# A change to a kernel

A Trainium2 kernel in Tile for eight cores. Each change is traced through the code before it is run; then its result is given, and at the end why.

## The inputs

From the reference program:

~~~python
kernel_name = 'mk_adj_resnorm_d1_adj_r2_c4870f'
_drawn_inputs = setup_float32
def setup_float32(seed: int=0):
    np.random.seed(seed)
    _w = jnp.asarray
    def _rec_inputs():
        import jax
        import jax.numpy as jnp
        _gk = jax.random.key(0)
        x = -0.001547 + 1.001 * jax.random.normal(jax.random.fold_in(_gk, 1), (1354, 64), jnp.float32)
        _w = (1.0 + jnp.arange(1354, dtype=jnp.float32)) ** (-0.5)
        _w = _w / _w.mean()
        _pij = jnp.clip(0.0118168 * _w[:, None] * _w[None, :], 0.0, 1.0)
        _a = jax.random.uniform(jax.random.fold_in(_gk, 2), (1354, 1354)) < _pij
        _a = jnp.logical_or(_a, jnp.eye(1354, dtype=bool))
        _af = _a.astype(jnp.float32)
        _af = _af * jax.random.uniform(jax.random.fold_in(_gk, 3), (1354, 1354), jnp.float32, 0.05, 1)
        adj = _af
        return (x, adj)
    x, adj = _rec_inputs()
    def _L0_gnn_setup():
        import jax, jax.numpy as jnp
        import numpy as np
        def _laplacian(A):
            d = jnp.sum(A, axis=-1)
            dinv = 1.0 / jnp.sqrt(d)
            return A * dinv[:, None] * dinv[None, :]
        def _poly(A, theta):
            t = jax.nn.sigmoid(theta)
            N = A.shape[-1]
            P = jnp.eye(N, dtype=A.dtype)
            seg = P
            for i in range(theta.shape[0]):
                seg = seg @ A
                P = P + seg * t[i]
            return P
        key = jax.random.key(0)
        k1, k2, k3, k4 = jax.random.split(key, 4)
        N, DIN, DOUT, K_CHEB = (2048, 64, 64, 2)
        return {'x': jax.random.normal(k1, (N, DIN), dtype=jnp.float32), 'A': jax.random.uniform(k2, (N, N), dtype=jnp.float32), 'theta': jax.random.normal(k3, (K_CHEB,), dtype=jnp.float32), 'W': jax.random.normal(k4, (DOUT, DIN), dtype=jnp.float32) / np.float32(np.sqrt(DIN)), 'b': jnp.zeros((DOUT,), dtype=jnp.float32), 'k': 4}
    _L0_gnn_all = _L0_gnn_setup()
    _L0_gnn_in = {k: v for k, v in _L0_gnn_all.items() if k in ('theta', 'W', 'b')}
    del _L0_gnn_all
    return {'x': x, 'adj': adj, 'L0_gnn_theta': _L0_gnn_in['theta'], 'L0_gnn_W': _L0_gnn_in['W'], 'L0_gnn_b': _L0_gnn_in['b']}
def setup_float32(seed=0):
    import zlib
    import numpy as np
    out = dict(_drawn_inputs(seed))
    spreads = {'L0_gnn_b': (0.0, 0.1)}
    factors = {'L0_gnn_theta': 64.0}
    for name, (base, spread) in spreads.items():
        noise = np.random.default_rng([zlib.crc32(name.encode()), seed]).standard_normal(out[name].shape)
        drawn = base * np.exp(spread * noise) if base else spread * noise
        out[name] = jnp.asarray(drawn.astype(out[name].dtype))
    for name, factor in factors.items():
        out[name] = (out[name] * factor).astype(out[name].dtype)
    return out
def setup_inputs():
    return {k: jnp.asarray(v).astype(jnp.bfloat16) for k, v in setup_float32(0).items()}
~~~

## The kernel

This version passes the check below.

~~~python
import numpy as np
import concourse.bass as bass
from concourse import mybir
BF = mybir.dt.bfloat16
F32 = mybir.dt.float32
ALU = mybir.AluOpType
ACTF = mybir.ActivationFunctionType
ET = mybir.EngineType
N = 1354
R = 176
NT = 11
NB = 11
HB = (80, 96)
HO = (0, 80)
def bank(b):
    return (b // 2, b % 2) if b < 8 else ((4, 0), (5, 0), (4, 1))[b - 8]
def col(t):
    return 2 * t if t < 5 else 2 * (t - 5) + 1
CH = [(0, 256), (256, 512), (512, 768), (768, 1024), (1024, 1280), (1280, N)]
def input_shard_spec():
    return {}
def kernel(tc, ins, outs):
    nc = tc.nc
    x, A, theta, W, bias, out = (
        ins["x"], ins["adj"], ins["L0_gnn_theta"], ins["L0_gnn_W"], ins["L0_gnn_b"], outs[0],
    )
    G8 = [list(range(8))]
    sync = mybir.DependencyInfo(mybir.DependencyClass.Sync, mybir.DependencyReason.DATA)
    tab = np.zeros((8, 128, 16), np.float32)
    for r in range(8):
        for m in range(16):
            tab[r, 16 * r + m, m] = 1.0
    tabd = nc.inline_tensor(tab.reshape(1024, 16), name="rank_rows")
    pid = nc.sync.partition_id()
    apid = nc.scalar.partition_id()
    with tc.sbuf_pool(name="sb", bufs=1) as sb, tc.psum_pool(name="ps", bufs=2) as pp, tc.psum_pool(name="pT", bufs=1) as pT:
        def ps(shape, dt=F32):
            return pp.tile(shape, dt, tag="ps", name="ps")
        def st(shape, dt, name):
            return sb.tile(shape, dt, name=name)
        Aa = st([128, NT, N], BF, "Aa")
        own = st([96, 2, 8 * R], BF, "own")
        AT = st([128, NT, R], BF, "AT")
        L = st([128, NT, R], BF, "L")
        E = st([128, 16], F32, "E")
        junk = st([96, 2, N], BF, "junk")
        ident = st([128, 128], BF, "ident")
        idf = st([128, 128], F32, "idf")
        zz = st([128, 2 * R], BF, "zz")
        xj = st([128, 10, 64], BF, "xj")
        xl = st([74, 64], BF, "xl")
        xT = st([64, NB, 128], BF, "xT")
        wm = st([64, 1], F32, "wm")
        xW = st([128, NB, 64], BF, "xW")
        Wt = st([64, 64], BF, "Wt")
        WT = st([64, 64], BF, "WT")
        xo = st([96, 2, 64], BF, "xo")
        bb = st([96, 64], BF, "bb")
        xb = st([96, 2, 64], F32, "xb")
        xbm = st([96, 2], F32, "xbm")
        th = st([128, 2], BF, "th")
        tt = st([128, 2], F32, "tt")
        eps = st([96, 1], F32, "eps")
        warm = st([96, 1], F32, "warm")
        sg = [st([128, 2, R], BF, f"sg{i}") for i in range(2)]
        Gh = [st([128, 2, R], BF, f"Gh{i}") for i in range(2)]
        xWh = st([128, 3, 64], BF, "xWh")
        Gt = [st([128, 2, R], F32, f"G{i}") for i in range(6)]
        St = [st([128, 2, R], BF, f"S{i}") for i in range(6)]
        dk = st([128, 12], F32, "dk")
        sel = st([36, 12], BF, "sel")
        dinv = st([128, 12], F32, "dinv")
        lk = st([128, 12], F32, "lk")
        dt0 = st([128, 12], F32, "dt0")
        u0 = st([128, 12, 2], BF, "u0")
        yk = st([128, 24], F32, "yk")
        ys = st([128, 12], F32, "ys")
        u = st([128, 12], F32, "u")
        u1 = st([128, 12, 2], BF, "u1")
        yo = st([96, 4], F32, "yo")
        wo = st([96, 2], F32, "wo")
        res = st([96, 2, 64], BF, "res")
        every = st([88, 16, 64], BF, "every")
        dp = st([96, 2, 2], F32, "dp")
        dsum = st([96, 2], F32, "dsum")
        sdo = st([96, 2], F32, "sdo")
        co = st([96, 2], F32, "co")
        cj = st([128, 12], F32, "cj")
        e = st([128, 12], F32, "e")
        ic3 = st([128, 3, 12], BF, "ic3")
        icS = st([36, 128], BF, "icS")
        icT = st([36, 12, 128], BF, "icT")
        t8 = st([96, 2, 8], F32, "t8")
        top = st([96, 2, 6, 8], F32, "top")
        with tc.collective(replica_groups=G8, shared_outs=[dk[:], yk[:], cj[:], every[:]], sems=5) as cc, \
                tc.manual_schedule(engines={ET.PE, ET.Activation, ET.DVE, ET.SP, ET.Pool}):
            s_d, s_y, s_w, s_o, s_p = cc.sems
            nc.vector.memset(eps[:], 1e-5)
            nc.scalar.dma_start(out=th[:], in_=theta[:].partition_broadcast(128))
            nc.scalar.activation(warm[:], eps[:], ACTF.Sigmoid)
            def own_rows(dst, src, eng1, r1):
                v = src[0:1280, :].rearrange("(b m) j -> b m j", m=128)
                ra = nc.s_assert_within(pid * 16 + 1280 - ((pid + 3) >> 3) * 48, 0, 1344,
                                        skip_runtime_bounds_check_because="16 * rank + 1280, 48 less from rank 5 on")
                rb = nc.s_assert_within((pid & 3) * 16 + 1290, 0, 1348,
                                        skip_runtime_bounds_check_because="16 * (rank mod 4) + 1290")
                nc.sync.dma_start(out=dst[0:80, 0], in_=v[0:5, bass.ds(pid * 16, 16), :])
                eng1.dma_start(out=dst[0:80, 1], in_=v[5:10, bass.ds(r1 * 16, 16), :])
                nc.sync.dma_start(out=dst[80:90, 1], in_=src[bass.ds(ra, 10), :])
                nc.sync.dma_start(out=dst[90:96, 1], in_=src[bass.ds(rb, 6), :])
            def load_chunk(i, after=None, part=None):
                c0, c1 = CH[i]
                d = []
                if part != 1:
                    d.append(nc.sync.dma_start(out=Aa[:, 0:10, c0:c1], in_=A[0:1280, c0:c1].rearrange("(t p) j -> p t j", p=128)))
                if part != 0:
                    d.append(nc.sync.dma_start(out=Aa[0:74, 10, c0:c1], in_=A[1280:N, c0:c1]))
                if after is not None:
                    tc.add_manual_dep(d[0].ins, after.ins.name, sync,
                                      reason="exchanges go ahead of the rows in the DMA queue")
            own_rows(own[:, :, 0:N], A, nc.scalar, apid)
            nc.sync.dma_start(out=xj[:], in_=x[0:1280, :].rearrange("(p b) f -> p b f", b=10))
            load_chunk(0)
            nc.sync.dma_start(out=E[:], in_=tabd[bass.ds(pid * 128, 128), :])
            nc.gpsimd.memset(ident[:], 0.0)
            nc.gpsimd.affine_select(out=ident[:], in_=ident[:], compare_op=ALU.not_equal, fill=1.0, base=0,
                                    pattern=[[-1, 128]], channel_multiplier=1)
            nc.gpsimd.memset(sel[:], 0.0)
            for z in range(3):
                nc.gpsimd.affine_select(out=sel[:], in_=sel[:], compare_op=ALU.not_equal, fill=1.0, base=-12 * z,
                                        pattern=[[-1, 12]], channel_multiplier=1)
            nc.vector.memset(zz[:], 0.0)
            nc.vector.memset(own[:, :, N:8 * R], 0.0)
            nc.vector.memset(Gt[4][:, 1, :], 0.0)
            nc.vector.memset(dp[:], 0.5)
            nc.vector.memset(top[:], 0.0)
            nc.vector.memset(t8[:], 0.0)
            nc.vector.tensor_copy(idf[:], ident[:])
            nc.scalar.activation(tt[:], th[:], ACTF.Sigmoid)
            nc.scalar.activation(warm[:], eps[:], ACTF.Abs_reciprocal_sqrt)
            scr = pT.tile([128, 2, R], F32, tag="T5", name="scr")
            Tb = [pT.tile([128, 2, R], F32, tag=f"T{i}", name="T") for i in range(5)]
            def t_zero(c):
                w = 2 if c < 5 else 1
                nc.tensor.matmul(Tb[c][:, 0:w, :], zz[:, 0:128], zz[:, 0:w * R], start=True, stop=False, skip_group_check=True)
            nc.tensor.matmul(scr[:], zz[:, 0:128], zz[:], start=True, stop=True, skip_group_check=True)
            for c in (0, 1, 2, 3, 4, 0, 1, 2, 3, 4):
                t_zero(c)
            SPL = 830
            for h in range(2):
                m = HB[h]
                nc.vector.tensor_scalar(junk[0:m, h, 0:SPL], own[0:m, h, 0:SPL], 1.0, 0.0, ALU.mult, ALU.add,
                                        accum_out=dp[0:m, h, 0:1])
                nc.scalar.activation(junk[0:m, h, SPL:N], own[0:m, h, SPL:N], ACTF.Copy, accum_out=dp[0:m, h, 1:2])
            di = nc.vector.tensor_tensor(dsum[:], dp[:, :, 0], dp[:, :, 1], ALU.add)
            own_pat = "R (b s) f -> S (R s) (b f)"
            inc = cc.remote_dma_broadcast_einops(dk[:], dsum[:], remote_sem=s_d, repeat=own_pat, sizes={"s": 16, "b": 6})
            cc.wait_inc(s_d, inc, acquire=[dk[:]])
            def own_t(h, pa, ts):
                m = HB[h]
                for k, t in enumerate(ts):
                    nc.tensor.transpose(pa[:, k, 0:m], own[0:m, h, 128 * t:128 * t + 128], ident[0:m, 0:m])
            pa0 = ps([128, NT, 80], BF)
            own_t(0, pa0, range(11))
            pa1 = ps([128, 10, 96], BF)
            own_t(1, pa1, range(10))
            pa2 = scr[:, 1, 0:48].bitcast(BF).unsqueeze(1)
            own_t(1, pa2, [10])
            nc.vector.tensor_copy(AT[:, :, 0:80], pa0[:])
            nc.scalar.copy(AT[:, 5:10, 80:R], pa1[:, 5:10])
            nc.vector.tensor_copy(AT[:, 0:5, 80:R], pa1[:, 0:5])
            nc.vector.tensor_copy(AT[:, 10, 80:R], pa2[:, 0, :])
            load_chunk(1, di)
            nc.sync.dma_start(out=xl[:], in_=x[1280:N, :])
            nc.sync.dma_start(out=Wt[:], in_=W[:, :])
            xTv = xT[:, 0:10, :].rearrange("d b p -> d (b p)").rearrange("d (p b) -> d b p", b=10)
            pxs = [ps([64, 6, 128], BF)]
            for b in range(6):
                nc.tensor.transpose(pxs[0][:, b, :], xj[:, b, :], ident[:])
            t_zero(1)
            t_zero(1)
            pxs.append(ps([64, 6, 128], BF))
            for b in range(6, 10):
                nc.tensor.transpose(pxs[1][:, b - 6, :], xj[:, b, :], ident[:])
            t_zero(1)
            t_zero(1)
            def t_init(c):
                if c < 4:
                    nc.scalar.activation(Tb[c][:], AT[:, 2 * c:2 * c + 2, :], ACTF.Copy, scale=tt[:, 0:1])
                elif c == 4:
                    nc.scalar.activation(Tb[c][:], AT[:, 8:11:2, :], ACTF.Copy, scale=tt[:, 0:1])
                else:
                    nc.scalar.activation(Tb[c][:, 0], AT[:, 9, :], ACTF.Copy, scale=tt[:, 0:1])
            def t_diag(b):
                n = 128 if b < 10 else 74
                c, o = bank(b)
                v = Tb[c][0:n, o, 16 * b:16 * b + 16]
                nc.vector.scalar_tensor_tensor(v, E[0:n], dk[0:n, col(b):col(b) + 1], v, ALU.mult, ALU.add)
            nc.scalar.activation(u0[:, :, 0], dk[:], ACTF.Abs_reciprocal_sqrt)
            nc.scalar.activation(dinv[:], dk[:], ACTF.Abs_reciprocal_sqrt)
            t_init(0)
            nc.vector.reciprocal(lk[:], dk[:])
            nc.vector.tensor_tensor(u0[:, :, 1], dinv[:], u0[:, :, 0], ALU.subtract)
            nc.vector.tensor_scalar(lk[:], lk[:], tt[:, 1:2], None, ALU.mult)
            def scale_rows(eng, t):
                k = lk[:, col(t):col(t) + 1]
                if eng is nc.scalar:
                    nc.scalar.activation(L[:, t, :], AT[:, t, :], ACTF.Copy, scale=k)
                else:
                    eng.tensor_scalar(L[:, t, :], AT[:, t, :], k, None, ALU.mult)
            for t in (0, 1, 2, 3, 4, 6, 7, 8):
                scale_rows(nc.vector, t)
            for t in (9, 10):
                scale_rows(nc.gpsimd, t)
            scale_rows(nc.scalar, 5)
            def matvec(pv, v):
                for h in range(2):
                    for t in range(NT):
                        nc.tensor.matmul(pv[0:HB[h], h, :], AT[:, t, HO[h]:HO[h] + HB[h]], v[:, col(t), :],
                                         start=(t == 0), stop=(t == NT - 1), skip_group_check=True)
            py = scr[0:96, 0, 0:4]
            matvec(py.rearrange("p (h z) -> p h z", z=2), u0)
            yi = nc.scalar.copy(yo[:], py)
            inc = cc.remote_dma_broadcast_einops(yk[:], yo[:], remote_sem=s_y, repeat=own_pat, sizes={"s": 16, "b": 6})
            cc.wait_inc(s_y, inc, acquire=[yk[:]])
            load_chunk(2, yi)
            own_rows(xo, x, nc.sync, pid)
            nc.sync.dma_start(out=bb[:], in_=bias[:].partition_broadcast(96))
            t_init(1)
            nc.vector.tensor_scalar(dt0[:], dinv[:], tt[:, 0:1], None, ALU.mult)
            nc.scalar.activation(sdo[:], dsum[:], ACTF.Abs_reciprocal_sqrt)
            nc.vector.tensor_tensor(sdo[:], sdo[:], dsum[:], ALU.mult)
            nc.scalar.copy(xTv[:, 0:6], pxs[0][:])
            def block(b, ts=range(NT)):
                c, o = bank(b)
                n = 128 if b < 10 else 74
                for t in ts:
                    k = 128 if t < 10 else 74
                    nc.tensor.matmul(Tb[c][0:n, o, :], Aa[0:k, t, 128 * b:128 * b + n], L[0:k, t, :],
                                     start=False, stop=(t == NT - 1), skip_group_check=True)
            block(0)
            block(1)
            ykv = yk[:].rearrange("p (c z) -> p c z", z=2)
            nc.vector.tensor_tensor(ys[:], ykv[:, :, 0], ykv[:, :, 1], ALU.add)
            nc.vector.tensor_tensor(ys[:], ys[:], lk[:], ALU.mult)
            nc.vector.tensor_tensor(u1[:, :, 0], ys[:], dt0[:], ALU.add)
            nc.vector.tensor_tensor(u[:], ys[:], dt0[:], ALU.add)
            nc.vector.tensor_tensor(u1[:, :, 1], u[:], u1[:, :, 0], ALU.subtract)
            nc.tensor.transpose(pxs[1][:, 4, 0:74], xl[:], ident[0:74, 0:74])
            nc.scalar.copy(xTv[:, 6:10], pxs[1][:, 0:4])
            nc.scalar.copy(xT[:, 10, 0:74], pxs[1][:, 4, 0:74])
            pz = scr[0:96, 0, 8:12].rearrange("p (h z) -> p h z", z=2)
            matvec(pz, u1)
            for b in range(4):
                t_diag(b)
            nc.vector.tensor_reduce(wo[:], pz, mybir.AxisListType.X, ALU.add)
            for h in range(2):
                nc.vector.scalar_tensor_tensor(wo[:, h:h + 1], wo[:, h:h + 1], sdo[:, h:h + 1], dsum[:, h:h + 1],
                                               ALU.mult, ALU.add)
            ci = nc.scalar.activation(co[:], wo[:], ACTF.Abs_reciprocal_sqrt)
            inc = cc.remote_dma_broadcast_einops(cj[:], co[:], remote_sem=s_w, repeat=own_pat, sizes={"s": 16, "b": 6})
            cc.wait_inc(s_w, inc, acquire=[cj[:]])
            load_chunk(3, ci)
            load_chunk(4)
            load_chunk(5)
            t_init(2)
            t_init(3)
            t_init(4)
            pw = ps([64, 64], BF)
            nc.tensor.transpose(pw[:], Wt[:], ident[0:64, 0:64])
            nc.vector.tensor_reduce(wm[:], pw[:], mybir.AxisListType.X, ALU.add)
            nc.vector.tensor_scalar(wm[:], wm[:], 1.0 / 64, None, ALU.mult)
            nc.vector.tensor_scalar(WT[:], pw[:], wm[:], None, ALU.subtract)
            for b in (4, 5, 6, 7, 8, 10):
                t_diag(b)
            block(2)
            block(3)
            Tb.append(pT.tile([128, 2, R], F32, tag="T5", name="T"))
            t_zero(5)
            nc.vector.reciprocal(e[:], cj[:])
            nc.vector.tensor_scalar(e[:], e[:], -0.5, None, ALU.mult)
            nc.vector.tensor_copy(ic3[:, 0], e[:])
            nc.vector.tensor_copy(ic3[:, 2], e[:])
            nc.vector.tensor_tensor(ic3[:, 1], e[:], ic3[:, 0], ALU.subtract)
            def xw(g):
                bs = range(0, 6) if g == 0 else range(6, NB)
                px = ps([128, 6, 64], F32)
                for b in bs:
                    n = 128 if b < 10 else 74
                    nc.tensor.matmul(px[0:n, b - bs[0], :], xT[:, b, 0:n], WT[:], start=True, stop=True,
                                     skip_group_check=True)
                if g == 0:
                    nc.scalar.copy(xW[:, 0:6, :], px[:])
                else:
                    nc.scalar.copy(xW[:, 6:10, :], px[:, 0:4])
                    nc.scalar.copy(xW[0:74, 10, :], px[0:74, 4])
            def icvec():
                pi = ps([36, 128], BF)
                nc.tensor.transpose(pi[:], ic3[:].rearrange("p z c -> p (z c)"), ident[:])
                nc.scalar.copy(icS[:], pi[:])
                nc.gpsimd.tensor_tensor(icT[:], icS[:].unsqueeze(1).to_broadcast([36, 12, 128]),
                                        sel[:].unsqueeze(2).to_broadcast([36, 12, 128]), ALU.mult)
            def evac(bs):
                for b in bs:
                    c, o = bank(b)
                    n = 128 if b < 10 else 74
                    nc.scalar.activation(Gt[c][0:n, o, :], Tb[c][0:n, o, :], ACTF.Copy, scale=cj[0:n, col(b):col(b) + 1])
            def tmax(bs, slot):
                w = 128 * len(bs) if slot is not None else 82
                pn = ps([96, 2, w])
                if slot is None:
                    for h in range(2):
                        nc.vector.max(pn[:, h, 74:82], top[:, h].rearrange("p c e -> p (c e)"))
                for h in range(2):
                    for k, b in enumerate(bs):
                        c, o = bank(b)
                        n = 128 if b < 10 else 74
                        nc.tensor.transpose(pn[0:HB[h], h, 128 * k:128 * k + n], Gt[c][0:n, o, HO[h]:HO[h] + HB[h]],
                                            idf[0:n, 0:n])
                for h in range(2):
                    nc.vector.max(top[0:HB[h], h, slot, :] if slot is not None else t8[0:HB[h], h, :], pn[0:HB[h], h, 0:w])
            def centre_own():
                for h in range(2):
                    m = HB[h]
                    nc.vector.tensor_tensor(xb[0:m, h], xo[0:m, h], bb[0:m], ALU.add)
                    nc.vector.tensor_reduce(xbm[0:m, h:h + 1], xb[0:m, h], mybir.AxisListType.X, ALU.add)
                    nc.gpsimd.tensor_scalar(xbm[0:m, h:h + 1], xbm[0:m, h:h + 1], 1.0 / 64, None, ALU.mult)
                    nc.gpsimd.tensor_tensor(xb[0:m, h], xb[0:m, h], xbm[0:m, h:h + 1].to_broadcast([m, 64]), ALU.subtract)
            def keep_warm(k):
                for c in range(k):
                    nc.tensor.matmul(Tb[c % 4][:], zz[:, 0:128], zz[:], start=False, stop=False, skip_group_check=True)
            evac((0, 1, 2, 3))
            block(4)
            tmax((0, 1), 0)
            block(5)
            tmax((2, 3), 1)
            evac((4, 5))
            t_init(5)
            t_diag(9)
            icvec()
            block(6)
            xw(0)
            tmax((4, 5), 2)
            block(7)
            evac((6, 7))
            xw(1)
            nc.gpsimd.tensor_scalar(xWh[:], xW[:, 0:3], 0.5, None, ALU.mult)
            for c in range(2):
                nc.gpsimd.tensor_copy(Gh[c][:, 0:2 - c], Gt[c][:, 0:2 - c])
            centre_own()
            block(8)
            tmax((6, 7), 3)
            evac((8,))
            block(9)
            tmax((8,), 4)
            evac((9,))
            block(10, range(0, 5))
            tmax((9,), 5)
            block(10, range(5, NT))
            keep_warm(3)
            evac((10,))
            tmax((10,), None)
            pr = ps([96, 2, 64])
            def aggregate(b, src, xs, last):
                n = 128 if b < 10 else 74
                for h in (1, 0):
                    nc.tensor.matmul(pr[0:HB[h], h, :], src[bank(b)[0]][0:n, bank(b)[1], HO[h]:HO[h] + HB[h]], xs[0:n, b, :],
                                     start=(src is Gh and b == 0 and h == 1), stop=last, skip_group_check=True)
            for b in range(3):
                aggregate(b, Gh, xWh, False)
            keep_warm(3)
            th3 = st([96, 2, 36], BF, "th3")
            thv = st([96, 2], F32, "thv")
            thT = st([36, R], BF, "thT")
            nc.vector.tensor_tensor(th3[:, :, 0:24], t8[:, :, 3:4].to_broadcast([96, 2, 24]), t8[:, :, 4:5].to_broadcast([96, 2, 24]),
                                    ALU.add)
            nc.vector.tensor_tensor(thv[:], t8[:, :, 3], t8[:, :, 4], ALU.add)
            nc.vector.tensor_tensor(th3[:, :, 24:36], thv[:].unsqueeze(2).to_broadcast([96, 2, 12]), th3[:, :, 0:12], ALU.subtract)
            pt = ps([36, R], BF)
            for h in range(2):
                nc.tensor.transpose(pt[:, HO[h]:HO[h] + HB[h]], th3[0:HB[h], h, :], ident[0:HB[h], 0:HB[h]])
            nc.vector.tensor_copy(thT[:], pt[:])
            keep_warm(2)
            for b in (0, 1, 4, 5, 2, 3, 6, 7, 8, 10, 9):
                c, j = bank(b)
                n = 128 if b < 10 else 74
                nc.tensor.matmul(Tb[c][0:n, j, :], icT[:, col(b), 0:n], thT[:], start=False, stop=True,
                                 skip_group_check=True)
            for b in range(3):
                c, j = bank(b)
                nc.scalar.activation(sg[c][:, j], Tb[c][:, j], ACTF.Sign)
                nc.gpsimd.tensor_tensor(St[c][:, j], sg[c][:, j], Gh[c][:, j], ALU.mult)
            for c, j0, j1 in ((2, 0, 2), (3, 0, 2), (1, 1, 2), (4, 0, 2), (5, 0, 1)):
                nc.vector.scalar_tensor_tensor(St[c][:, j0:j1, :], Tb[c][:, j0:j1, :], 0.0, Gt[c][:, j0:j1, :],
                                               ALU.is_ge, ALU.mult)
            for b in (4, 5, 0, 6, 7, 1, 3, 8, 10, 2, 9):
                aggregate(b, St, xWh if b < 3 else xW, b == 9)
            o = st([96, 2, 64], F32, "o")
            sq = st([96, 2, 64], F32, "sq")
            vs = st([96, 2], F32, "vs")
            rs = st([96, 2], F32, "rs")
            for h in range(2):
                m = HB[h]
                nc.vector.scalar_tensor_tensor(o[0:m, h, :], pr[0:m, h, :], co[0:m, h:h + 1], xb[0:m, h, :], ALU.mult, ALU.add)
            nc.scalar.activation(sq[0:80, 0, :], o[0:80, 0, :], ACTF.Square, accum_out=vs[0:80, 0:1])
            nc.scalar.activation(rs[0:80, 0:1], vs[0:80, 0:1], ACTF.Abs_reciprocal_sqrt, bias=eps[0:80], scale=1.0 / 64)
            nc.vector.scalar_tensor_tensor(sq[:, 1, :], o[:, 1, :], 1.0, o[:, 1, :], ALU.mult, ALU.mult, accum_out=vs[:, 1:2])
            nc.scalar.activation(rs[:, 1:2], vs[:, 1:2], ACTF.Abs_reciprocal_sqrt, bias=eps[:], scale=1.0 / 64)
            incs = []
            for h in range(2):
                m = HB[h]
                nc.vector.tensor_scalar(res[0:m, h, :], o[0:m, h, :], rs[0:m, h:h + 1], None, ALU.mult)
                incs.append(cc.remote_dma_broadcast_einops(every[40 * h:40 * h + m // 2], res[0:m, h, :], remote_sem=(s_o, s_p)[h],
                                                           repeat="R (b s) f -> S (b R) s f", sizes={"s": 16, "b": m // 16}))
            ov = out[0:1344, :].rearrange("(p r) f -> p (r f)", r=16)
            ev = every[:].rearrange("p s f -> p (s f)")
            cc.wait_inc(s_o, incs[0], acquire=[every[0:40]])
            nc.sync.dma_start(out=ov[0:40], in_=ev[0:40])
            cc.wait_inc(s_p, incs[1], acquire=[every[40:88]])
            nc.scalar.dma_start(out=ov[40:84], in_=ev[40:84])
            nc.sync.dma_start(out=out[1344:N, :].rearrange("r f -> (r f)").unsqueeze(0), in_=ev[84:85, 0:640])
~~~

## The check

Each version is built for the chip and then run in the instruction-level simulator with its race detector on. The run must end, and the outputs must be finite and agree with the reference within bounds. A version can fail by a data race, a semaphore race, a deadlock, NaN or inf, wrong values, a read of memory that it has not written, or a refusal by the build. The simulator fills memory that was never written with NaN and refuses most reads of bytes that still belong to an earlier tile. Tile gives a tile its slot at its first write; tiles of one tag take their slots in the order in which the code first writes them, while other ready work may be reordered; a deadlock over slots is found when the kernel is built.

## Change 1, to the kernel above

~~~diff
--- before.py
+++ after.py
@@ -62,9 +62,12 @@
         tt = st([128, 2], F32, "tt")
         eps = st([96, 1], F32, "eps")
         warm = st([96, 1], F32, "warm")
-        sg = [st([128, 2, R], BF, f"sg{i}") for i in range(2)]
-        Gh = [st([128, 2, R], BF, f"Gh{i}") for i in range(2)]
-        xWh = st([128, 3, 64], BF, "xWh")
+        sg = [st([128, 2, R], BF, f"sg{i}") for i in range(3)]
+        Gh = [st([128, 2, R], BF, f"Gh{i}") for i in range(3)]
+        xWh = st([128, 6, 64], BF, "xWh")
+        xbc = st([96, 2, 64], F32, "xbc")
+        sco = st([96, 2], F32, "sco")
+        epb = st([96, 2], F32, "epb")
         Gt = [st([128, 2, R], F32, f"G{i}") for i in range(6)]
         St = [st([128, 2, R], BF, f"S{i}") for i in range(6)]
         dk = st([128, 12], F32, "dk")
@@ -108,20 +111,23 @@
                 eng1.dma_start(out=dst[0:80, 1], in_=v[5:10, bass.ds(r1 * 16, 16), :])
                 nc.sync.dma_start(out=dst[80:90, 1], in_=src[bass.ds(ra, 10), :])
                 nc.sync.dma_start(out=dst[90:96, 1], in_=src[bass.ds(rb, 6), :])
-            def load_chunk(i, after=None, part=None):
+            def load_chunk(i, t0=0, t1=NT, after=None):
                 c0, c1 = CH[i]
                 d = []
-                if part != 1:
-                    d.append(nc.sync.dma_start(out=Aa[:, 0:10, c0:c1], in_=A[0:1280, c0:c1].rearrange("(t p) j -> p t j", p=128)))
-                if part != 0:
+                m = min(t1, 10)
+                if t0 < m:
+                    d.append(nc.sync.dma_start(out=Aa[:, t0:m, c0:c1],
+                                               in_=A[128 * t0:128 * m, c0:c1].rearrange("(t p) j -> p t j", p=128)))
+                if t1 == NT:
                     d.append(nc.sync.dma_start(out=Aa[0:74, 10, c0:c1], in_=A[1280:N, c0:c1]))
                 if after is not None:
                     tc.add_manual_dep(d[0].ins, after.ins.name, sync,
                                       reason="exchanges go ahead of the rows in the DMA queue")
             own_rows(own[:, :, 0:N], A, nc.scalar, apid)
-            nc.sync.dma_start(out=xj[:], in_=x[0:1280, :].rearrange("(p b) f -> p b f", b=10))
-            load_chunk(0)
+            load_chunk(0, 0, 9)
             nc.sync.dma_start(out=E[:], in_=tabd[bass.ds(pid * 128, 128), :])
+            nc.sync.dma_start(out=Wt[:], in_=W[:, :])
+            nc.sync.dma_start(out=xl[:], in_=x[1280:N, :])
             nc.gpsimd.memset(ident[:], 0.0)
             nc.gpsimd.affine_select(out=ident[:], in_=ident[:], compare_op=ALU.not_equal, fill=1.0, base=0,
                                     pattern=[[-1, 128]], channel_multiplier=1)
@@ -132,6 +138,7 @@
             nc.vector.memset(zz[:], 0.0)
             nc.vector.memset(own[:, :, N:8 * R], 0.0)
             nc.vector.memset(Gt[4][:, 1, :], 0.0)
+            nc.vector.memset(xo[:], 0.0)
             nc.vector.memset(dp[:], 0.5)
             nc.vector.memset(top[:], 0.0)
             nc.vector.memset(t8[:], 0.0)
@@ -146,7 +153,7 @@
             nc.tensor.matmul(scr[:], zz[:, 0:128], zz[:], start=True, stop=True, skip_group_check=True)
             for c in (0, 1, 2, 3, 4, 0, 1, 2, 3, 4):
                 t_zero(c)
-            SPL = 830
+            SPL = 900
             for h in range(2):
                 m = HB[h]
                 nc.vector.tensor_scalar(junk[0:m, h, 0:SPL], own[0:m, h, 0:SPL], 1.0, 0.0, ALU.mult, ALU.add,
@@ -170,20 +177,10 @@
             nc.scalar.copy(AT[:, 5:10, 80:R], pa1[:, 5:10])
             nc.vector.tensor_copy(AT[:, 0:5, 80:R], pa1[:, 0:5])
             nc.vector.tensor_copy(AT[:, 10, 80:R], pa2[:, 0, :])
-            load_chunk(1, di)
-            nc.sync.dma_start(out=xl[:], in_=x[1280:N, :])
-            nc.sync.dma_start(out=Wt[:], in_=W[:, :])
-            xTv = xT[:, 0:10, :].rearrange("d b p -> d (b p)").rearrange("d (p b) -> d b p", b=10)
-            pxs = [ps([64, 6, 128], BF)]
-            for b in range(6):
-                nc.tensor.transpose(pxs[0][:, b, :], xj[:, b, :], ident[:])
-            t_zero(1)
-            t_zero(1)
-            pxs.append(ps([64, 6, 128], BF))
-            for b in range(6, 10):
-                nc.tensor.transpose(pxs[1][:, b - 6, :], xj[:, b, :], ident[:])
-            t_zero(1)
-            t_zero(1)
+            load_chunk(0, 9, NT, di)
+            load_chunk(1, 0, 5)
+            for c in (1, 2, 3, 4, 1, 2, 3):
+                t_zero(c)
             def t_init(c):
                 if c < 4:
                     nc.scalar.activation(Tb[c][:], AT[:, 2 * c:2 * c + 2, :], ACTF.Copy, scale=tt[:, 0:1])
@@ -223,14 +220,25 @@
             yi = nc.scalar.copy(yo[:], py)
             inc = cc.remote_dma_broadcast_einops(yk[:], yo[:], remote_sem=s_y, repeat=own_pat, sizes={"s": 16, "b": 6})
             cc.wait_inc(s_y, inc, acquire=[yk[:]])
-            load_chunk(2, yi)
-            own_rows(xo, x, nc.sync, pid)
-            nc.sync.dma_start(out=bb[:], in_=bias[:].partition_broadcast(96))
+            load_chunk(1, 5, NT, yi)
+            nc.sync.dma_start(out=xj[:], in_=x[0:1280, :].rearrange("(p b) f -> p b f", b=10))
+            load_chunk(2)
             t_init(1)
             nc.vector.tensor_scalar(dt0[:], dinv[:], tt[:, 0:1], None, ALU.mult)
             nc.scalar.activation(sdo[:], dsum[:], ACTF.Abs_reciprocal_sqrt)
-            nc.vector.tensor_tensor(sdo[:], sdo[:], dsum[:], ALU.mult)
-            nc.scalar.copy(xTv[:, 0:6], pxs[0][:])
+            t_diag(2)
+            t_diag(3)
+            xTv = xT[:, 0:10, :].rearrange("d b p -> d (b p)").rearrange("d (p b) -> d b p", b=10)
+            def x_t(g):
+                bs = range(0, 6) if g == 0 else range(6, 10)
+                px = ps([64, 6, 128], BF)
+                for b in bs:
+                    nc.tensor.transpose(px[:, b - bs[0], :], xj[:, b, :], ident[:])
+                if g == 1:
+                    nc.tensor.transpose(px[:, 4, 0:74], xl[:], ident[0:74, 0:74])
+                nc.scalar.copy(xTv[:, bs[0]:bs[0] + len(bs)], px[:, 0:len(bs)])
+                if g == 1:
+                    nc.scalar.copy(xT[:, 10, 0:74], px[:, 4, 0:74])
             def block(b, ts=range(NT)):
                 c, o = bank(b)
                 n = 128 if b < 10 else 74
@@ -246,13 +254,11 @@
             nc.vector.tensor_tensor(u1[:, :, 0], ys[:], dt0[:], ALU.add)
             nc.vector.tensor_tensor(u[:], ys[:], dt0[:], ALU.add)
             nc.vector.tensor_tensor(u1[:, :, 1], u[:], u1[:, :, 0], ALU.subtract)
-            nc.tensor.transpose(pxs[1][:, 4, 0:74], xl[:], ident[0:74, 0:74])
-            nc.scalar.copy(xTv[:, 6:10], pxs[1][:, 0:4])
-            nc.scalar.copy(xT[:, 10, 0:74], pxs[1][:, 4, 0:74])
             pz = scr[0:96, 0, 8:12].rearrange("p (h z) -> p h z", z=2)
             matvec(pz, u1)
-            for b in range(4):
-                t_diag(b)
+            nc.vector.tensor_tensor(sdo[:], sdo[:], dsum[:], ALU.mult)
+            t_diag(0)
+            t_diag(1)
             nc.vector.tensor_reduce(wo[:], pz, mybir.AxisListType.X, ALU.add)
             for h in range(2):
                 nc.vector.scalar_tensor_tensor(wo[:, h:h + 1], wo[:, h:h + 1], sdo[:, h:h + 1], dsum[:, h:h + 1],
@@ -260,12 +266,17 @@
             ci = nc.scalar.activation(co[:], wo[:], ACTF.Abs_reciprocal_sqrt)
             inc = cc.remote_dma_broadcast_einops(cj[:], co[:], remote_sem=s_w, repeat=own_pat, sizes={"s": 16, "b": 6})
             cc.wait_inc(s_w, inc, acquire=[cj[:]])
-            load_chunk(3, ci)
+            load_chunk(3, after=ci)
             load_chunk(4)
+            own_rows(xo, x, nc.sync, pid)
+            nc.sync.dma_start(out=bb[:], in_=bias[:].partition_broadcast(96))
             load_chunk(5)
             t_init(2)
             t_init(3)
             t_init(4)
+            block(2)
+            block(3)
+            x_t(0)
             pw = ps([64, 64], BF)
             nc.tensor.transpose(pw[:], Wt[:], ident[0:64, 0:64])
             nc.vector.tensor_reduce(wm[:], pw[:], mybir.AxisListType.X, ALU.add)
@@ -273,8 +284,6 @@
             nc.vector.tensor_scalar(WT[:], pw[:], wm[:], None, ALU.subtract)
             for b in (4, 5, 6, 7, 8, 10):
                 t_diag(b)
-            block(2)
-            block(3)
             Tb.append(pT.tile([128, 2, R], F32, tag="T5", name="T"))
             t_zero(5)
             nc.vector.reciprocal(e[:], cj[:])
@@ -290,7 +299,7 @@
                     nc.tensor.matmul(px[0:n, b - bs[0], :], xT[:, b, 0:n], WT[:], start=True, stop=True,
                                      skip_group_check=True)
                 if g == 0:
-                    nc.scalar.copy(xW[:, 0:6, :], px[:])
+                    nc.scalar.activation(xWh[:], px[:], ACTF.Copy, scale=0.5)
                 else:
                     nc.scalar.copy(xW[:, 6:10, :], px[:, 0:4])
                     nc.scalar.copy(xW[0:74, 10, :], px[0:74, 4])
@@ -320,17 +329,16 @@
                 for h in range(2):
                     nc.vector.max(top[0:HB[h], h, slot, :] if slot is not None else t8[0:HB[h], h, :], pn[0:HB[h], h, 0:w])
             def centre_own():
-                for h in range(2):
-                    m = HB[h]
-                    nc.vector.tensor_tensor(xb[0:m, h], xo[0:m, h], bb[0:m], ALU.add)
-                    nc.vector.tensor_reduce(xbm[0:m, h:h + 1], xb[0:m, h], mybir.AxisListType.X, ALU.add)
-                    nc.gpsimd.tensor_scalar(xbm[0:m, h:h + 1], xbm[0:m, h:h + 1], 1.0 / 64, None, ALU.mult)
-                    nc.gpsimd.tensor_tensor(xb[0:m, h], xb[0:m, h], xbm[0:m, h:h + 1].to_broadcast([m, 64]), ALU.subtract)
+                nc.vector.tensor_tensor(xb[:], xo[:], bb[:].unsqueeze(1).to_broadcast([96, 2, 64]), ALU.add)
+                nc.vector.tensor_reduce(xbm[:], xb[:], mybir.AxisListType.X, ALU.add)
+                nc.gpsimd.tensor_scalar(xbm[:], xbm[:], 1.0 / 64, None, ALU.mult)
+                nc.gpsimd.tensor_tensor(xb[:], xb[:], xbm[:].unsqueeze(2).to_broadcast([96, 2, 64]), ALU.subtract)
             def keep_warm(k):
                 for c in range(k):
                     nc.tensor.matmul(Tb[c % 4][:], zz[:, 0:128], zz[:], start=False, stop=False, skip_group_check=True)
             evac((0, 1, 2, 3))
             block(4)
+            x_t(1)
             tmax((0, 1), 0)
             block(5)
             tmax((2, 3), 1)
@@ -344,10 +352,12 @@
             block(7)
             evac((6, 7))
             xw(1)
-            nc.gpsimd.tensor_scalar(xWh[:], xW[:, 0:3], 0.5, None, ALU.mult)
-            for c in range(2):
-                nc.gpsimd.tensor_copy(Gh[c][:, 0:2 - c], Gt[c][:, 0:2 - c])
+            for c in range(3):
+                nc.gpsimd.tensor_copy(Gh[c][:], Gt[c][:])
             centre_own()
+            nc.vector.tensor_tensor(sco[:], wo[:], co[:], ALU.mult)
+            nc.vector.tensor_scalar(epb[:], wo[:], 1e-5, None, ALU.mult)
+            nc.gpsimd.tensor_tensor(xbc[:], xb[:], sco[:].unsqueeze(2).to_broadcast([96, 2, 64]), ALU.mult)
             block(8)
             tmax((6, 7), 3)
             evac((8,))
@@ -361,14 +371,17 @@
             evac((10,))
             tmax((10,), None)
             pr = ps([96, 2, 64])
-            def aggregate(b, src, xs, last):
+            def aggregate(b, src, xs, h, last):
                 n = 128 if b < 10 else 74
-                for h in (1, 0):
-                    nc.tensor.matmul(pr[0:HB[h], h, :], src[bank(b)[0]][0:n, bank(b)[1], HO[h]:HO[h] + HB[h]], xs[0:n, b, :],
-                                     start=(src is Gh and b == 0 and h == 1), stop=last, skip_group_check=True)
-            for b in range(3):
-                aggregate(b, Gh, xWh, False)
-            keep_warm(3)
+                c, j = bank(b)
+                nc.tensor.matmul(pr[0:HB[h], h, :], src[c][0:n, j, HO[h]:HO[h] + HB[h]], xs[0:n, b, :],
+                                 start=False, stop=last, skip_group_check=True)
+            for h in (1, 0):
+                m = HB[h]
+                nc.tensor.matmul(pr[0:m, h, :], idf[0:m, 0:m], xbc[0:m, h, :], start=(h == 1), stop=False, skip_group_check=True)
+                for b in range(6):
+                    aggregate(b, Gh, xWh, h, False)
+            keep_warm(2)
             th3 = st([96, 2, 36], BF, "th3")
             thv = st([96, 2], F32, "thv")
             thT = st([36, R], BF, "thT")
@@ -381,35 +394,41 @@
                 nc.tensor.transpose(pt[:, HO[h]:HO[h] + HB[h]], th3[0:HB[h], h, :], ident[0:HB[h], 0:HB[h]])
             nc.vector.tensor_copy(thT[:], pt[:])
             keep_warm(2)
-            for b in (0, 1, 4, 5, 2, 3, 6, 7, 8, 10, 9):
+            for b in (9, 0, 1, 6, 7, 2, 3, 8, 10, 4, 5):
                 c, j = bank(b)
                 n = 128 if b < 10 else 74
                 nc.tensor.matmul(Tb[c][0:n, j, :], icT[:, col(b), 0:n], thT[:], start=False, stop=True,
                                  skip_group_check=True)
-            for b in range(3):
-                c, j = bank(b)
-                nc.scalar.activation(sg[c][:, j], Tb[c][:, j], ACTF.Sign)
-                nc.gpsimd.tensor_tensor(St[c][:, j], sg[c][:, j], Gh[c][:, j], ALU.mult)
-            for c, j0, j1 in ((2, 0, 2), (3, 0, 2), (1, 1, 2), (4, 0, 2), (5, 0, 1)):
-                nc.vector.scalar_tensor_tensor(St[c][:, j0:j1, :], Tb[c][:, j0:j1, :], 0.0, Gt[c][:, j0:j1, :],
-                                               ALU.is_ge, ALU.mult)
-            for b in (4, 5, 0, 6, 7, 1, 3, 8, 10, 2, 9):
-                aggregate(b, St, xWh if b < 3 else xW, b == 9)
-            o = st([96, 2, 64], F32, "o")
+            def direct(c, w=2):
+                nc.vector.scalar_tensor_tensor(St[c][:, 0:w, :], Tb[c][:, 0:w, :], 0.0, Gt[c][:, 0:w, :], ALU.is_ge, ALU.mult)
+            def signed(eng, c, j0, j1):
+                nc.scalar.activation(sg[c][:, j0:j1], Tb[c][:, j0:j1], ACTF.Sign)
+                eng.tensor_tensor(St[c][:, j0:j1], sg[c][:, j0:j1], Gh[c][:, j0:j1], ALU.mult)
+            direct(5, 1)
+            signed(nc.gpsimd, 0, 0, 1)
+            signed(nc.gpsimd, 0, 1, 2)
+            direct(3)
+            signed(nc.gpsimd, 1, 0, 1)
+            direct(4)
+            signed(nc.vector, 1, 1, 2)
+            signed(nc.vector, 2, 0, 2)
+            for b in (9, 0, 6, 7, 1, 8, 10, 3, 4, 5, 2):
+                for h in range(2):
+                    aggregate(b, St, xWh if b < 6 else xW, h, b == 2)
             sq = st([96, 2, 64], F32, "sq")
             vs = st([96, 2], F32, "vs")
             rs = st([96, 2], F32, "rs")
-            for h in range(2):
-                m = HB[h]
-                nc.vector.scalar_tensor_tensor(o[0:m, h, :], pr[0:m, h, :], co[0:m, h:h + 1], xb[0:m, h, :], ALU.mult, ALU.add)
-            nc.scalar.activation(sq[0:80, 0, :], o[0:80, 0, :], ACTF.Square, accum_out=vs[0:80, 0:1])
-            nc.scalar.activation(rs[0:80, 0:1], vs[0:80, 0:1], ACTF.Abs_reciprocal_sqrt, bias=eps[0:80], scale=1.0 / 64)
-            nc.vector.scalar_tensor_tensor(sq[:, 1, :], o[:, 1, :], 1.0, o[:, 1, :], ALU.mult, ALU.mult, accum_out=vs[:, 1:2])
-            nc.scalar.activation(rs[:, 1:2], vs[:, 1:2], ACTF.Abs_reciprocal_sqrt, bias=eps[:], scale=1.0 / 64)
+            nc.scalar.activation(sq[0:80, 0, :], pr[0:80, 0], ACTF.Square, accum_out=vs[0:80, 0:1])
+            o1 = st([96, 64], F32, "o1")
+            nc.vector.tensor_copy(o1[:], pr[:, 1])
+            nc.vector.scalar_tensor_tensor(sq[:, 1, :], o1[:], 1.0, o1[:], ALU.mult, ALU.mult, accum_out=vs[:, 1:2])
+            nc.scalar.activation(rs[0:80, 0:1], vs[0:80, 0:1], ACTF.Abs_reciprocal_sqrt, bias=epb[0:80, 0:1], scale=1.0 / 64)
+            nc.scalar.activation(rs[:, 1:2], vs[:, 1:2], ACTF.Abs_reciprocal_sqrt, bias=epb[:, 1:2], scale=1.0 / 64)
+            nc.vector.tensor_scalar(res[0:80, 0, :], pr[0:80, 0], rs[0:80, 0:1], None, ALU.mult)
+            nc.vector.tensor_scalar(res[:, 1, :], o1[:], rs[:, 1:2], None, ALU.mult)
             incs = []
             for h in range(2):
                 m = HB[h]
-                nc.vector.tensor_scalar(res[0:m, h, :], o[0:m, h, :], rs[0:m, h:h + 1], None, ALU.mult)
                 incs.append(cc.remote_dma_broadcast_einops(every[40 * h:40 * h + m // 2], res[0:m, h, :], remote_sem=(s_o, s_p)[h],
                                                            repeat="R (b s) f -> S (b R) s f", sizes={"s": 16, "b": m // 16}))
             ov = out[0:1344, :].rearrange("(p r) f -> p (r f)", r=16)
~~~

### Trace

1. Hunks in order.
 - `sg` and `Gh` grow from 2 to 3 tiles and `xWh` from 3 to 6 blocks. `xbc`, `sco` and `epb` are new.
 - `load_chunk` takes `t0, t1, after`. Chunk 0 loads as t 0..8, then 9..10 after `di`. `Wt` and `xl` load early, `xj` late.
 - `memset(xo)` is new, and `SPL` becomes 900.
 - `pxs` goes, and seven `t_zero` calls fill the gap. Chunk 1 is split 0..4 / 5..10.
 - `x_t(g)` takes one "ps" tile per call.
 - `t_diag(2)` and `t_diag(3)` move before the u1 work, and the `sdo` product moves after `matvec(pz, u1)`.
 - `own_rows(xo…)` and `bb` move after chunk 4. Blocks 2 and 3 move before `pw`.
 - `xw(0)` writes `xWh` directly. `centre_own` is merged over h.
 - `pr` starts with an fp32 identity matmul of `xbc`. Selection and tail are rewritten; `o` goes and `o1` comes.

2. `load_chunk` arithmetic.
 - (0,0,9): m=9, so rows 0:1152 go into `Aa[:,0:9]`; t1 is not NT, so there is no tail.
 - (0,9,NT,di): m=10, so rows 1152:1280 go into t=9, and the 74-row tail follows.
 - (1,0,5) and (1,5,NT,yi): rows 0:640, then 640:1280 and the tail.
 - (2), (3, after=ci), (4), (5): whole.
 `d` is never empty, so `d[0]` exists. Every (t, chunk) is written once, under the slices that `block` reads.

3. Can SP block itself through the manual dependencies? `di` needs `own`, queued earlier. `yi` needs `matvec(u0)`, which reads AT, u0 and hence dk, and no Aa. `ci` needs `matvec(pz, u1)`, which follows blocks 0 and 1 on PE. Those use columns 0:256, all chunk 0, requested before `yi`. Blocks 2 and 3 use columns 256:512, chunk 1, requested before `ci`. No cycle.

4. Bits and order on T banks. The extra `t_zero` for 1,2,3,4,1,2,3 precedes `matvec(u0)`, and `t_init(1)` and later follow it, so data are not wiped. They skip bank 0, whose `t_init(0)` comes soon after. `t_zero` leaves bits set, so `block` with `start=False` adds onto the Act data, which the Trainium skill's PSUM page gives as the rule. `t_diag(2)` and `t_diag(3)` come after `t_init(1)` in program order and before block 2. `t_diag(0)` and `t_diag(1)` add after blocks 0 and 1, and before `evac`. Each is applied once: 2,3; 0,1; 4,5,6,7,8,10; 9.

5. Is "ps" with two slots free of a cycle? First writes: pa0, pa1, px0, pw, px1, pn(0,1), pn(2,3), pi, xw0, pn(4,5) and so on.
 - px0 takes a slot after the DVE copy of pa0, and pw after the pa1 copies.
 - px1 needs px0 or pw released; px0 is released by `nc.scalar.copy(xTv…)`, which stands on Act after `t_init(4)` and before `evac((0,1,2,3))`.
 - pn(0,1) needs the other one of px0 and pw released; pw is released by three DVE lines, which wait only on PE's transpose.
 - pn(2,3) needs px1 or pn(0,1) released; px1 is released by Act copies after `evac((0,1,2,3))`, which needs blocks 0..3 and cj.
 PE reaches blocks 2 and 3 before px0, and they need only `t_init(1)`, `t_diag(2)`, `t_diag(3)` and chunk 1. No edge points back.

6. T5: `t_zero(5)` needs the last scr read, the `wo` reduce on DVE, which stands before `pw`'s reduce there. It closes.

7. x path. `xTv` puts (b,p) at flat p*10+b, so xT block 0 needs all ten b. `x_t(0)` writes 0:6; `x_t(1)` writes 6:10 and block 10. Both precede `xw(0)` in the code. `px` uses 6 × 128 × 2 = 1536 bytes per partition, within a bank. No `pxs` name remains.

8. `xw(0)` now leaves `xW[:,0:6]` unwritten. Is it read? `aggregate(b, St, xWh if b < 6 else xW, …)` takes xW for 6..10 only, and the Gh loop is `range(6)` with xWh. The old gpsimd read of `xW[:,0:3]` is removed. Unread.

9. Selection coverage. b 0..5 lie in banks 0..2: `signed` covers (0,0), (0,1), (1,0), (1,1) and (2,0:2). `direct(3)` covers 6,7, `direct(4)` 8,10, and `direct(5,1)` 9. The sum (Gh + sign·Gh)·xW/2 is G·xW or 0. `Gh[c]` is copied whole after the evacs of 0..5. Threshold matmuls name all eleven blocks. Pool operands are all SBUF. `Gt[4][:,1]` rows 74 up come from the memset.

10. Algebra of the tail. co = wo^-0.5, so sco = wo·co = sqrt(wo). Then pr = agg + xb·sqrt(wo), which is old o divided by co. The variance scales by wo, and `epb` = 1e-5·wo scales eps alike, so `pr*rs` equals the old `o*rs`. The `sdo` product still runs on DVE before the `wo` lines that use it.

11. Unwritten rows. Merged `centre_own` reads `xo[80:96,0]`, which no DMA writes; `memset(xo[:], 0.0)` does, and stands before the DMAs. `wo[80:96,0]`: scr was zeroed by the first matmul and `dp` is 0.5+0.5, so wo is 1 there, finite. `sco`, `epb` and `xbc` follow.

12. `pr` bits. h=1 goes first with `start=True` over partitions 0:96, clearing the bank in three quadrants. For h=0 the first write finds columns 0:64 clear and overwrites, and the rest add. Both identity operands are fp32 in SBUF, m by m and m by 64. Reads take `pr[0:80,0]` and `pr[:,1]`, both written. `stop` falls at b=2, the last of the list.

13. Act's Square and DVE's `tensor_copy(o1…)` read one pr bank. The PSUM page says reads by two engines collide too. Could they overlap? They are accesses to one pool tile, and the framework orders any same-bank pair of two engines within a tensor, so the pair is serialised.

14. Final engine orders. DVE runs direct 5, 3, 4, then the two products that wait on Act's Sign. Act waits only on PE's threshold matmuls, and PE's St loop waits on both. `pr`'s identity waits on Pool's `xbc`, which needs icT, Gh and `centre_own`, all upstream. The s_o and s_p waits are untouched.

15. Numerics. Ties at Sign give half weight, but the threshold is the sum of the fourth and fifth maxima, halved through `-0.5`; an exact zero needs near-equal values. Blocks 3..5 take the bf16 Gh, a rounding that St already had.

16. Weighing. No fault was found. The riskiest new access is the merged read of `xo[80:96,0]`, closed by `memset(xo[:], 0.0)`; next is the shared pr bank, closed by bank-level ordering. Some risk remains in builder treatment of the fp32 matmul in the group. Forecast: it passes.

Verdict before the run: it passes the check (chance of passing: 84 in 100).

### Result

The version passed the check.

## Why change 1 passed

A near version read memory that it had not written, or went out of bounds:

~~~text
concourse.bass_interp.WorkerFailure: Worker process crashed during simulation: 1 (exit code 1), 2 (exit code 1), 3 (exit code 1), 4 (exit code 1), 5 (exit code 1), 6 (exit code 1), 7 (exit code 1), 8 (exit code 1)
Worker 1 raised RuntimeError: Attempt to read data for sbuf tensor xb_125 (id: 24) accessed memory that's partially uninitialized
(The other workers' errors are in this exception's `raised`, and on stderr.)
~~~

From that version to this one (the hunks that bear on the fault; 9 others are left out):

~~~diff
--- before.py
+++ after.py
@@ -137,4 +139,5 @@
             nc.vector.memset(own[:, :, N:8 * R], 0.0)
             nc.vector.memset(Gt[4][:, 1, :], 0.0)
+            nc.vector.memset(xo[:], 0.0)
             nc.vector.memset(dp[:], 0.5)
             nc.vector.memset(top[:], 0.0)
@@ -328,10 +330,8 @@
                     nc.vector.max(top[0:HB[h], h, slot, :] if slot is not None else t8[0:HB[h], h, :], pn[0:HB[h], h, 0:w])
             def centre_own():
-                for h in range(2):
-                    m = HB[h]
-                    nc.vector.tensor_tensor(xb[0:m, h], xo[0:m, h], bb[0:m], ALU.add)
-                    nc.vector.tensor_reduce(xbm[0:m, h:h + 1], xb[0:m, h], mybir.AxisListType.X, ALU.add)
-                    nc.gpsimd.tensor_scalar(xbm[0:m, h:h + 1], xbm[0:m, h:h + 1], 1.0 / 64, None, ALU.mult)
-                    nc.gpsimd.tensor_tensor(xb[0:m, h], xb[0:m, h], xbm[0:m, h:h + 1].to_broadcast([m, 64]), ALU.subtract)
+                nc.vector.tensor_tensor(xb[:], xo[:], bb[:].unsqueeze(1).to_broadcast([96, 2, 64]), ALU.add)
+                nc.vector.tensor_reduce(xbm[:], xb[:], mybir.AxisListType.X, ALU.add)
+                nc.gpsimd.tensor_scalar(xbm[:], xbm[:], 1.0 / 64, None, ALU.mult)
+                nc.gpsimd.tensor_tensor(xb[:], xb[:], xbm[:].unsqueeze(2).to_broadcast([96, 2, 64]), ALU.subtract)
             def keep_warm(k):
                 for c in range(k):
~~~

The place most likely to break was the early operand of the new fp32 matmul. `xbc` is computed over all 96 partitions and both halves from `xb`, and half 0 has only 80 real rows. `own_rows(xo, x, nc.sync, pid)` writes `dst[0:80, 0]` and, for half 1, rows 0:80, 80:90 and 90:96, so no DMA fills `xo[80:96, 0]`.

The near version kept the per-half loop with `m = HB[h]`, so `xb[80:96, 0]` was never written, yet some line read `xb` beyond what was written: "sbuf tensor xb_125 ... partially uninitialized". The message names the tensor and not the reader, and the near version's reader is not among the printed hunks; that it was the full-width `xbc` product is likely, since the reads of `xb` in the loop are cut to `m` rows.

Here two lines together close it: `nc.vector.memset(xo[:], 0.0)` fills the missing rows, and the merged `nc.vector.tensor_tensor(xb[:], xo[:], bb[:]...)` carries them into `xb`. The memset alone would not, as the old loop never wrote those rows. `sco` there is finite, since `dp` is preset to 0.5 and the first `scr` matmul zeroed the rows of `pz` that `matvec` does not write. The deciding rule, that most reads of unwritten bytes are refused, this one among them, comes from the check and the message.

The trace in hindsight. The forecast was right, and step 11 decided it: it asks who writes `xo[80:96,0]` and finds the memset before the DMAs, with the merged add carrying it on.

Two false steps. Step 5: "PE reaches blocks 2 and 3 before px0, and they need only `t_init(1)`, `t_diag(2)`, `t_diag(3)` and chunk 1"; they also need `L`, written by `scale_rows`. That is upstream, so its conclusion stands. Step 14: "PE's St loop waits on both", said of DVE and Act, leaves out Pool; the `St` tiles are written by DVE and by the three `signed(nc.gpsimd, ...)` products, and Act's Sign only feeds those products and the two `signed(nc.vector, ...)` ones through `sg`. Pool there waits on Sign and on `Gh`, both upstream, so no cycle arises.

Step 13 rests on the framework's same-bank ordering for the shared `pr` tile; the pass agrees with it in the simulator and settles nothing about the chip. The doubt in step 16 about the fp32 matmul inside the group is settled for the build.

To carry over. When per-half operations cut to the real rows are merged or followed by a full-width one, check that some line writes the padding rows of every operand, through each intermediate tile, before the first full-width read.
